# A change to a kernel

A Trainium2 kernel in Tile. Each change is traced through the code before it is run; then its result is given, and at the end why.

## The inputs

From the reference program:

~~~python
kernel_name = 'mk_hybrid_d1_jaxref_r8_64bb93'
~~~

The reference program's inputs, by name, type and shape:

~~~text
L0_attn_a_x: float32 [8, 512, 128]
L0_attn_a_Wq: float32 [128, 128]
L0_attn_a_Wk: float32 [128, 128]
L0_attn_a_Wv: float32 [128, 128]
L0_attn_a_Wb: float32 [16, 128]
L0_attn_a_Wo: float32 [128, 128]
L0_attn_a_conv_q: float32 [128, 4]
L0_attn_a_conv_k: float32 [128, 4]
L0_attn_a_conv_v: float32 [128, 4]
L0_attn_a_o_norm_w: float32 [8]
L0_attn_b_Wq: float32 [128, 128]
L0_attn_b_Wk: float32 [128, 128]
L0_attn_b_Wv: float32 [128, 128]
L0_attn_b_Wo: float32 [128, 128]
L0_attn_b_bo: float32 [128]
L0_ffn_Wg: float32 [128, 8]
L0_ffn_W1: float32 [8, 128, 256]
L0_ffn_W2: float32 [8, 256, 128]
~~~

## The kernel

This version passes the check below. Parts that the changes do not touch are left out, as marked.

~~~python
from contextlib import ExitStack
import concourse.bass as bass
import concourse.tile as tile
from concourse import mybir
from concourse.masks import make_identity
from concourse._compat import with_exitstack
F32 = mybir.dt.float32
BF16 = mybir.dt.bfloat16
I32 = mybir.dt.int32
AF = mybir.ActivationFunctionType
ALU = mybir.AluOpType
AX = mybir.AxisListType
PSUM = bass.MemoryType.PSUM
DRAM = bass.MemoryType.DRAM
P = 128
NH = 16
HD = 8
NB = 8
CH = 64
HB = 4
NE = 8
NF = 256
NBK = 15
V1 = HD + 1
TK = 4
SUB = 4
LANES = 4
LEAD = 4
WTS = 4
GENERAL = 5
SETS = 3
AHEAD = 8
# ... lines 33 to 35 left out
ATT_A_EPS = 1e-6
# ... lines 37 to 39 left out
class Event:
    at = None
class Weaver:
# ... lines 43 to 45 left out
        self.now, self.on, self.lag = 0.0, None, 0.0
        self.live = []
        self.rank = 0
    def took(self, engine, us, lag=0.1, table=None, lands=0.0):
        start = max(self.clock.get(engine, 0.0), self.now if engine == self.on else self.seen())
        if table and table != self.table:
            self.table = table
            start += 1.3
        self.clock[engine] = start + us
        self.now, self.on, self.lag = start + us + lands, engine, lag
    def seen(self):
        return self.now + self.lag
    def goes_on(self, at):
        if at > self.seen():
            self.now, self.on, self.lag = at, None, 0.0
    def spawn(self, stream, rank=None):
        ended = Event()
        def run():
            yield from stream
            ended.at = self.seen()
        state = self.now, self.on, self.lag
        self.live.append([state, self.rank if rank is None else rank, run(), None])
        return ended
# ... lines 69 to 92 left out
class Slots:
    def __init__(self, weaver, pool, shape, key, n, held=None):
        self.weaver, self.pool, self.shape, self.key, self.held = weaver, pool, shape, key, held
        self.free = [(0.0, i) for i in range(n)]
        self.freed = Event()
        self.taken = {}
    def take(self, name):
        while not self.free:
            yield self.freed
        at, i = min(self.free)
        self.free.remove((at, i))
        self.weaver.goes_on(at)
        if self.held:
            t = self.held[i]
        else:
            t = self.pool.tile(self.shape, F32, tag=f"{self.key}{i}", name=f"{self.key}_{name}")
        self.taken[id(t)] = t, i
        return t
    def give(self, t):
        _, i = self.taken.pop(id(t))
        self.free.append((self.weaver.seen(), i))
        self.freed.at = self.weaver.seen()
        self.freed = Event()
class Timed:
    def __init__(self, weaver, engine, key):
        self.weaver, self.engine, self.key = weaver, engine, key
# ... lines 119 to 169 left out
):
    nc = tc.nc
    B, T, D = x.shape
    NCH = T // CH
    ND = NH * HD
    const = ctx.enter_context(tc.tile_pool(name="const", bufs=1))
    dram = ctx.enter_context(tc.tile_pool(name="dram", bufs=2, space=DRAM))
    xp = ctx.enter_context(tc.tile_pool(name="xp", bufs=LEAD + 2))
    work = ctx.enter_context(tc.tile_pool(name="work", bufs=1))
    small = ctx.enter_context(tc.tile_pool(name="small", bufs=1))
    pair = ctx.enter_context(tc.tile_pool(name="pair", bufs=2))
    slots = ctx.enter_context(tc.tile_pool(name="slots", bufs=1))
    ps = ctx.enter_context(tc.tile_pool(name="ps", bufs=1, space=PSUM))
    factors = ps.tile([P, 2, 2, SUB, TK, HD], F32, name="factors")
    weaver = Weaver()
    spawn = weaver.spawn
    pe = Timed(weaver, nc.tensor, "PE")
# ... lines 187 to 189 left out
    sp = Timed(weaver, nc.sync, "SP")
# ... lines 191 to 198 left out
    wg = const.tile([P, NE + 1], F32, name="wg")
    nc.scalar.dma_start(wg[:, 0:NE], f_wg)
    nc.vector.memset(wg[:, NE:], 1.0 / D)
    w12 = dram.tile([NE, P, 2 * NF], F32, name="w12", bufs=1)
    wb = const.tile([P, 3 * D], F32, name="wb")
    wob = const.tile([P, D], F32, name="wob")
    bob = const.tile([P, D], F32, name="bob")
# ... lines 206 to 210 left out
    nc.vector.tensor_scalar(woa, woa, onw, None, ALU.mult)
# ... lines 212 to 217 left out
    hmask = const.tile([P, ND + NH], F32, name="hmask")
    nc.gpsimd.memset(hmask, 1.0)
    for lo, w in ((0, HD), (ND, 1)):
        hm = hmask[:, lo : lo + NH * w].rearrange("p (h e) -> p h e", e=w)
        nc.gpsimd.affine_select(
            out=hm, in_=hm, compare_op=ALU.is_ge, fill=0.0, base=0,
            pattern=[[-HD, NH], [0, w]], channel_multiplier=1,
        )
        nc.gpsimd.affine_select(
            out=hm, in_=hm, compare_op=ALU.is_ge, fill=0.0, base=HD - 1,
            pattern=[[HD, NH], [0, w]], channel_multiplier=-1,
# ... lines 229 to 232 left out
    earlier = const.tile([P, P], BF16, name="earlier")
# ... lines 234 to 236 left out
    helds = [const.tile([P, HB + 1, NE], BF16, name=f"held_{i}") for i in range(SETS)]
    rows_by_expert = [
        [dram.tile([NBK * P, D], F32, name=f"{way}_{i}", bufs=1) for way in ("there", "back")]
        for i in range(SETS)
    ]
    def blocks(rows):
        return rows.rearrange("(i p) d -> p i d", p=P)
    mhalf = const.tile([P, HB], F32, name="mhalf")
    nc.gpsimd.memset(mhalf, -0.5)
    wc = const.tile([P, 3, 4, D], F32, name="wc")
    late = const.tile([P, NB, 3], F32, name="late")
    nc.gpsimd.memset(late, 0.0)
    sbd = const.tile([P, NB, ND + NH], F32, name="sbd")
# ... lines 250 to 267 stand in the diff
        )
        nc.gpsimd.memset(ones, 1.0)
        nc.gpsimd.memset(below, 0.0)
        for e in range(1, NE + 1):
            nc.gpsimd.memset(below[:, e, 0:e], 1.0)
        for i in range(NBK):
# ... lines 274 to 313 stand in the diff
            yield "PE"
            pe.transpose(pt[:, 0:P], wa[:, s * D : (s + 1) * D], ident)
            wT = yield from ys.take(f"wT_{s}")
            wT4 = wT.rearrange("p b t -> p (b t)").rearrange("p (k d) -> p k d", k=4)
            for k in range(4):
                yield "DVE"
                dve.tensor_scalar(wT4[:, k], pt[:, 0:P], cw[:, s, k : k + 1], None, ALU.mult)
            banks.give(pt)
            pt = yield from banks.take(f"wc_{s}")
            yield "PE"
            for k in range(4):
                pe.transpose(pt[:, k * P : (k + 1) * P], wT4[:, k], ident)
            yield "ACT"
            act.copy(wc[:, s].rearrange("p k d -> p (k d)"), pt)
            banks.give(pt)
            ys.give(wT)
    def centred(w, n, name):
        pt = yield from banks.take(f"cw_{name}")
        yield "PE"
        pe.matmul(pt[:, 0:n], centre, w, start=True, stop=True)
        yield "ACT"
        act.copy(w, pt[:, 0:n])
        banks.give(pt)
    xts = {}
    done = {}
    def fired(*key):
        return done.setdefault(key, Event())
    def fire(*key):
        fired(*key).at = weaver.seen()
    def all_of(events):
        for e in events:
            yield e
    def layer_norm(xt, name, tag):
        st = small.tile([P, HB, 6], F32, tag="st" + tag, name=f"st_{name}")
        mv = small.tile([P, HB, 2], F32, tag="mv" + tag, name=f"mv_{name}")
        for j in range(HB):
            yield "DVE"
            dve.bn_stats(st[:, j, :], xt[:, j, :])
            dve.bn_aggr(mv[:, j, :], st[:, j, :])
        rs = small.tile([P, 2, HB], F32, tag="rs" + tag, name=f"rs_{name}")
        yield "POOL"
        pool.tensor_scalar(rs[:, 0], mv[:, :, 1], LN_EPS, None, ALU.add)
# ... lines 356 to 359 left out
        xn = work.tile([P, HB, D], F32, tag="xn" + tag, name=f"xn_{name}")
# ... lines 361 to 367 left out
    def inverse_deviation(xt, mean, name, tag):
# ... lines 369 to 377 left out
        dve.tensor_tensor(rs, rs, ss, ALU.add)
        yield "POOL"
        pool.tensor_scalar(rs, rs, LN_EPS, None, ALU.add)
        pool.tensor_tensor(rs, rs, mhalf, ALU.pow)
        weaver.took("POOL", 0.8)
        return rs
    def transposed(src, dst, name, n=HB):
        pt = yield from banks.take(f"pt_{name}")
        yield "PE"
# ... lines 387 to 389 left out
        act.copy(dst[:, 0 : n * P], pt[:, 0 : n * P])
        banks.give(pt)
    def in_units(dram, c, i):
        return dram[:, c * CH : (c + 1) * CH, :].rearrange("(j i) t d -> i t j d", i=2)[i]
    NS = CH // TK
    ready = {}
    resident = []
    def prepare(c):
        n = f"a{c}"
        scr = dram.tile([3, NB, NH * HD, CH], F32, tag="scr", name=f"scr_{c}")
        scb = dram.tile([NB, NH, CH], F32, tag="scb", name=f"scb_{c}")
        xt = xp.tile([P, HB, D], F32, tag="x", name=f"x_{n}")
        xts[c] = xt
        yield "SP"
        for i in range(2):
            sp.dma_start(xt[i * CH : (i + 1) * CH], in_units(x, c, i))
        xn = yield from layer_norm(xt, n, "a")
        xnT = work.tile([P, NB, CH + 3], F32, tag="xnTa", name=f"xnT_{n}")
        pt = yield from banks.take(f"pt_{n}")
        yield "PE"
        for j in range(HB):
            pe.transpose(pt[:, j * P : (j + 1) * P], xn[:, j, :], ident)
        yield "ACT"
        act.copy(xnT[:, :, 0:3], late)
        act.copy(xnT[:, :, 3:], pt.rearrange("p (b t) -> p b t", b=NB))
        banks.give(pt)
        if c + 1 < NCH:
            yield "ACT"
            act.copy(late, xnT[:, :, CH:])
        qk = pair.tile([P, 2, HD, CH], F32, tag="qk", name=f"qk_{c}", bufs=1)
# ... lines 420 to 426 stand in the diff
            bt = yield from ys.take(f"bt_{n}")
            yield "PE"
            pe.matmul(pb[:NH, :], wa[:, 3 * D :], xnT[:, :, 3:], start=True, stop=True)
            yield "exp"
            act.activation(
                bt[:NH], pb[:NH, :].rearrange("p (b t) -> p b t", b=NB), AF.Tanh, scale=0.5
            )
            banks.give(pb)
            yield "SP"
            sp.dma_start(scb.rearrange("b h t -> h b t"), bt[:NH])
            ys.give(bt)
# ... lines 438 to 443 stand in the diff
                pe.matmul(
                    pp, wc[:, s, k, :], xnT[:, :, k : k + CH], start=(k == 0), stop=(k == 3)
                )
            y = yield from ys.take(f"{n}_{s}")
            yield "silu"
            act.activation(y, pp.rearrange("p (b t) -> p b t", b=NB), AF.Silu)
            banks.give(pp)
            yield "SP"
            sp.dma_start(scr[s].rearrange("b c t -> c b t"), y)
            ys.give(y)
            yield "SP"
            sp.dma_start(
                qk[:, s] if s < 2 else vv, scr[s].rearrange("b (h d) t -> (b h) d t", d=HD)
# ... lines 457 to 475 stand in the diff
        yield "DVE"
# ... lines 477 to 490 stand in the diff
            br.unsqueeze(1).to_broadcast([P, HD, CH]), ALU.mult,
        )
        steps = "p (s i) d -> p s i d"
# ... lines 494 to 502 stand in the diff
        yield "DVE"
        dve.tensor_reduce(kk[:, 0:NP], pr, AX.X, ALU.add)
        yield "DVE"
        dve.tensor_tensor(
            w01, W2[:, :, 0, :], kk[:, 0:NP].unsqueeze(2).to_broadcast([P, NP, 2 * HD]), ALU.mult
# ... lines 508 to 514 stand in the diff
                pr[:, :, i], k4[:, :, 0:2, :],
                W4[:, :, 2 + i, 0:HD].unsqueeze(2).to_broadcast([P, NS, 2, HD]), ALU.mult,
            )
# ... lines 518 to 539 stand in the diff
            yield "DVE"
            dve.tensor_reduce(qks, pq, AX.X, ALU.add)
        products = spawn(of_q())
# ... lines 543 to 550 stand in the diff
            if c >= LEAD + 2:
                yield fired("out", c - LEAD - 2)
# ... lines 553 to 569 stand in the diff
            weaver.now -= 2.6
        weaver.now += 8.0
        yield from all_of([spawn(centred(flat[e][:, 0:NF], NF, f"w1_{e}")) for e in range(NE)])
        resident.extend(flat)
        fire("resident")
    oTs = {}
    def projections(c, g, Wp):
        pj = yield from pjs.take(f"{c}_{g}")
        Wk = factors[:, g % 2, 0]
        def values():
            yield "ACT"
            act.copy(Wk, Wp[:, g * SUB : (g + 1) * SUB, :, 0:HD])
            yield "ACT"
            act.copy(pj[:, :, :, :, HD], Wp[:, g * SUB : (g + 1) * SUB, :, HD:])
        return pj, Wk, spawn(values(), -50)
    def recurring():
        after = yield from sts.take("0_0")
        nc.vector.memset(after[:, 0, TK], 0.0)
        for c in range(NCH):
            yield 10 * c - 5
            yield fired("ready", c)
# ... lines 591 to 597 stand in the diff
            next_pj, next_Wk, next_values = yield from projections(c, 0, Wp)
            for g in range(NS // SUB):
                s0 = g * SUB
                st = after
                last = c + 1 == NCH and g + 1 == NS // SUB
                if not last:
                    after = yield from sts.take(f"{c}_{g + 1}")
                pj = next_pj
                yield next_values
                Wk = next_Wk
                vg = factors[:, g % 2, 1]
                if g + 1 < NS // SUB:
                    next_pj, next_Wk, next_values = yield from projections(c, g + 1, Wp)
                for s in range(SUB):
                    S = st[:, s, TK]
                    yield "DVE"
                    dve.tensor_tensor(
                        pj[:, s, :, :, 0:HD],
                        S.unsqueeze(1).to_broadcast([P, TK, HD, HD]),
                        Wk[:, s].unsqueeze(2).to_broadcast([P, TK, HD, HD]),
                        ALU.mult,
                    )
                    yield "DVE"
                    dve.tensor_reduce(vg[:, s], pj[:, s], AX.X, ALU.add)
                    yield "DVE"
                    dve.tensor_tensor(
                        st[:, s, 0:TK],
                        vg[:, s].unsqueeze(3).to_broadcast([P, TK, HD, HD]),
                        knp[:, s0 + s].unsqueeze(2).to_broadcast([P, TK, HD, HD]),
                        ALU.mult,
                    )
                    terms = st[:, s].rearrange("p i m d -> p m d i")
                    yield "DVE"
                    if s + 1 < SUB or last:
                        dve.tensor_reduce(st[:, s + 1, TK], terms, AX.X, ALU.add)
                    else:
# ... lines 634 to 647 stand in the diff
                            yield "POOL"
                            pool.tensor_tensor(
                                po[:, j], st[:, i : i + SUB, TK],
                                qnp[:, s0 : s0 + SUB, 2 * i + j, :].unsqueeze(2)
                                .to_broadcast([P, SUB, HD, HD]),
                                ALU.mult,
                            )
                        yield "DVE"
                        dve.tensor_reduce(
                            op[:, s0 : s0 + SUB, 2 * i : 2 * i + 2, :]
                            .rearrange("p s j m -> p j s m"),
# ... lines 659 to 674 stand in the diff
            qk[:, 0:2].rearrange("p i s -> p s i").unsqueeze(3).to_broadcast([P, NS, 2, HD]),
            ALU.mult,
        )
# ... lines 678 to 683 stand in the diff
        yield "ACT"
        act.activation(so, o, AF.Square)
        rms = pair.tile([P, CH], F32, tag="rms", name=f"rms_{c}", bufs=1)
        yield "DVE"
        dve.tensor_reduce(rms, so, AX.X, ALU.add)
        dve.scalar_tensor_tensor(rms, nrm[:, 0], ATT_A_EPS * HD * HD, rms, ALU.mult, ALU.add)
        yield "sqrt"
        act.activation(rms, rms, AF.Sqrt, scale=1.0 / HD)
        yield "DVE"
        dve.reciprocal(rms, rms)
        on = pair.tile([P, HD, CH], F32, tag="so", name=f"on_{c}", bufs=1)
# ... lines 695 to 704 stand in the diff
        fire("delta", c)
    def all_experts(xt, xnT, wk, hots, name, tag, m_):
        cb = small.tile([P, HB, NE], F32, tag="base" + tag, name=f"cb_{name}")
        yield "DVE"
        dve.tensor_tensor(
            hots, hots, wk.unsqueeze(3).to_broadcast([P, 2, HB, NE]), ALU.mult
        )
        dve.tensor_tensor(
            cb, hots[:, 0], hots[:, 1], ALU.add
        )
        scaled = {}
        scw = dram.tile([NE, HB * P], F32, tag="scw", name=f"scw_{name}")
        def spread():
            pt = yield from banks.take(f"pw_{name}")
            yield "PE"
            pe.transpose(pt[0 : HB * NE, 0:P], cb.rearrange("p b e -> p (b e)"), ident)
            cT = small.tile([HB * NE, P], F32, tag="cT", name=f"cT_{name}", bufs=2)
            yield "ACT"
            act.copy(cT, pt[0 : HB * NE, 0:P])
            banks.give(pt)
            yield "SP"
            for b in range(HB):
                sp.dma_start(
                    scw[:, b * P : (b + 1) * P], cT[b * NE : (b + 1) * NE]
                )
                last = weaver.now
                weaver.now -= 2.6
            weaver.now = last
        def expert(e):
            if e < 2:
                xs = yield from m_.take(f"xs_{name}_{e}")
                yield "POOL"
                pool.tensor_tensor(xs, xt, cb[:, :, e : e + 1].to_broadcast([P, HB, D]), ALU.mult)
                xsT = yield from wts.take(f"xsT_{name}_{e}")
                yield from transposed(xs, xsT, f"{name}_{e}")
                m_.give(xs)
            else:
                yield spreading
                xsT = yield from wts.take(f"xsT_{name}_{e}")
                yield "SP"
                sp.dma_start(xsT, scw[e : e + 1].to_broadcast([P, HB * P]))
                yield "POOL"
# ... lines 747 to 750 left out
        py = yield from long_banks.take(f"py_{name}")
        summed = None
        for i in range(2 * NE):
# ... lines 754 to 756 left out
            ph = yield from banks.take(f"ph_{name}_{i}")
            hT = yield from hTs.take(f"{name}_{i}")
# ... lines 759 to 776 left out
            summed = spawn(second())
# ... lines 778 to 791 left out
    def moe(xt, name, tag):
# ... lines 793 to 797 left out
        xd, yd = rows_by_expert[own]
        held, m_ = helds[own], ms[own]
# ... lines 800 to 806 left out
        shape = [P, HB, NE]
# ... lines 808 to 894 left out
        up = small.tile([P, NE], F32, tag="up" + tag, name=f"up_{name}")
# ... lines 896 to 912 left out
        rows = small.tile([P, 2 * HB], I32, tag="rows" + tag, name=f"rows_{name}")
        loaded, turns = {}, {}
        def weights():
# ... lines 916 to 925 left out
            for i in range(NBK):
# ... lines 927 to 929 left out
                wt = yield from wts.take(f"{name}_{i}")
                yield "SP"
                now = weaver.now
# ... lines 933 to 940 left out
        for k in range(2):
            for at in range(HB):
                yield fired("weighed", name, k, at)
                yield "POOL"
                sent = pool.indirect_dma_start(
                    out=xd,
                    out_offset=bass.IndirectOffsetOnAxis(ap=rows[:, k * HB + at : k * HB + at + 1], axis=0),
# ... lines 948 to 957 left out
        weaver.now = there
        xsTs_ = {}
        def sorted_rows(g):
# ... lines 961 to 964 left out
            xsT = yield from xsTs.take(f"{name}_{g}")
# ... lines 966 to 970 left out
        for g in range(0, NBK, 4):
            n = min(4, NBK - g)
            yield turned[g]
            xsT = xsTs_[g]
            py = yield from long_banks.take(f"py_{name}_{g}")
            def pair_of(h, m):
                for j in range(m):
                    yield fired("loaded", name, g + h + j)
                ph = yield from banks.take(f"ph_{name}_{g}_{h}")
                yield "PE"
                for j in range(m):
                    for f in range(2):
                        at = (2 * j + f) * P
                        pe.matmul(
                            ph[:, at : at + P], loaded[g + h + j][:, f * P : (f + 1) * P],
                            xsT[:, (h + j) * P : (h + j + 1) * P], start=True, stop=True,
                        )
                hT = yield from hTs.take(f"{name}_{g}_{h}")
                yield "ACT"
                act.activation(hT[:, 0 : 2 * m * P], ph[:, 0 : 2 * m * P], AF.Relu)
                banks.give(ph)
                yield "PE"
                for j in range(m):
                    for f in range(2):
                        at = (2 * j + f) * P
                        pe.matmul(
                            py[:, (h + j) * P : (h + j + 1) * P], hT[:, at : at + P],
                            loaded[g + h + j][:, NF + f * D : NF + (f + 1) * D],
                            start=(f == 0), stop=(f == 1),
                        )
                hTs.give(hT)
                for j in range(m):
                    wts.give(loaded[g + h + j])
                    ahead[own].give(turns[g + h + j])
            pairs = [spawn(pair_of(h, min(2, n - h))) for h in range(0, n, 2)]
            yield from all_of(pairs)
            xsTs.give(xsT)
            if g + 8 < NBK:
                turned[g + 8] = spawn(sorted_rows(g + 8))
            def put(g=g, n=n, py=py):
                yb = yield from ybs.take(f"{name}_{g}")
                yield "ACT"
                act.copy(yb[:, 0:n, :], py[:, 0 : n * P].rearrange("p (b d) -> p b d", b=n))
                long_banks.give(py)
                yield "SP"
                sp.dma_start(blocks(yd)[:, g : g + n, :], yb[:, 0:n, :])
                ybs.give(yb)
# ... lines 1018 to 1033 stand in the diff
        yield "PE"
        for j in range(HB):
            pe.matmul(po[:, j * D : (j + 1) * D], lhsT[:, j], w, start=True, stop=True)
        yield "DVE"
        dve.tensor_tensor(xt, xt, po.rearrange("p (b d) -> p b d", b=HB), ALU.add)
        banks.give(po)
    def attend(c, j, xnT, rs, nrs, att):
        n = f"b{c}_{j}"
        ph = yield from phs.take(n)
        v1 = yield from vs.take(n)
        mn = yield from mns.take(n)
        pp = yield from banks.take(f"pp_{n}")
        yield "PE"
        pe.matmul(pp[:, 0 : 3 * D], xnT[:, j * P : (j + 1) * P], wb, start=True, stop=True)
        yield "ACT"
        act.activation(mn, pp[:, 0 : 2 * D], AF.Relu, scale=nrs[:, j : j + 1])
        act.activation(pp[:, 0 : 2 * D], pp[:, 0 : 2 * D], AF.Relu, scale=rs[:, j : j + 1])
        yield "exp"
        act.activation(mn, mn, AF.Exp, scale=-1.0)
        act.mul(v1[:, 0:ND], pp[:, 2 * D : 3 * D], rs[:, j : j + 1])
        yield "DVE"
        dve.tensor_tensor(ph, pp[:, 0 : 2 * D], mn, ALU.add)
        banks.give(pp)
        mns.give(mn)
        kv = yield from kvs.take(n)
        yield "POOL"
        pool.tensor_tensor(
            kv,
            ph[:, D:].rearrange("p (h d) -> p h d", d=HD).unsqueeze(2)
            .to_broadcast([P, NH, HD, HD]),
            v1[:, 0:ND].rearrange("p (h e) -> p h e", e=HD).unsqueeze(3)
            .to_broadcast([P, NH, HD, HD]),
            ALU.mult,
        )
        kvf = kv.rearrange("p h e d -> p (h e d)")
        qs = yield from qss.take(n)
        q = ph[:, 0:D].rearrange("p (h d) -> p h d", d=HD)
        nh = NH // 2
        def by_q(g):
            pc = yield from banks.take(f"pc_{n}_{g}")
            yield "PE"
# ... lines 1075 to 1092 left out
        both = [spawn(by_q(g)) for g in range(2)]
        multiplied = both + [spawn(by_q_itself())]
        if c > 0:
            qT = yield from qTs.take(n)
            turned = spawn(turn())
        yield from all_of(both)
        kvs.give(kv)
        yield from all_of(multiplied)
        nd = yield from nds.take(n)
        yield "DVE"
        dve.tensor_reduce(nd, qs.rearrange("p (m d) -> p m d", d=HD), AX.X, ALU.add)
        qss.give(qs)
        dn = yield from dns.take(n)
        if c > 0:
            yield turned
            yield fired("state", c - 1, j)
            pS = yield from banks.take(f"pS_{n}")
            yield "PE"
            for i in range(2):
                pe.matmul(
                    pS[i * CH : (i + 1) * CH, 0 : ND + NH], qT[:, i * CH : (i + 1) * CH],
                    sbd[:, 2 * j + i, :], start=True, stop=True,
                )
            qTs.give(qT)
            yield "DVE"
            dve.scalar_tensor_tensor(
                dn, nd[:, ND:], ATT_B_EPS, pS[:, ND : ND + NH], ALU.add, ALU.add
            )
            dve.tensor_tensor(nd[:, 0:ND], nd[:, 0:ND], pS[:, 0:ND], ALU.add)
            banks.give(pS)
        else:
            yield "DVE"
            dve.scalar_tensor_tensor(dn, nd[:, ND:], ATT_B_EPS, nd[:, ND:], ALU.add, ALU.max)
        yield "DVE"
        dve.reciprocal(dn, dn)
        dve.tensor_tensor(
            att[:, j, :].rearrange("p (h d) -> p h d", d=HD),
            nd[:, 0:ND].rearrange("p (h d) -> p h d", d=HD),
            dn.unsqueeze(2).to_broadcast([P, NH, HD]), ALU.mult,
        )
        nds.give(nd)
# ... lines 1134 to 1139 stand in the diff
                    yield "PE"
# ... lines 1141 to 1159 stand in the diff
        spawn(keep())
    def linear_attention(c, xt, tag):
        n = f"b{c}"
        xnT_ = yield from xns.take(f"xnT_{n}")
        xnT = xnT_.rearrange("p b d -> p (b d)")
        yield from transposed(xt, xnT, n)
        pm = yield from banks.take(f"pm_{n}")
        yield "PE"
        for j in range(HB):
            pe.matmul(
                pm[:, j : j + 1], xnT[:, j * P : (j + 1) * P], wg[:, NE:], start=True, stop=True
            )
        mean = small.tile([P, HB], F32, tag="mean" + tag, name=f"mean_{n}")
        yield "DVE"
        dve.tensor_copy(mean, pm[:, 0:HB])
        banks.give(pm)
        rs = yield from inverse_deviation(xt, mean, n, tag)
        nrs = small.tile([P, HB], F32, tag="nrs" + tag, name=f"nrs_{n}")
        yield "DVE"
        dve.tensor_scalar(nrs, rs, -1.0, None, ALU.mult)
        def biased():
            yield "POOL"
            pool.tensor_tensor(xt, xt, bob.unsqueeze(1).to_broadcast([P, HB, D]), ALU.add)
        bias = spawn(biased())
        att = yield from xns.take(f"att_{n}")
        yield from all_of([spawn(attend(c, j, xnT, rs, nrs, att)) for j in range(HB)])
        yield from transposed(att, xnT, f"t_{n}")
        xns.give(att)
        yield bias
        yield from add_projected(xt, xnT_, wob, n)
        xns.give(xnT_)
    def layers(lane):
        for c in range(lane, NCH, LANES):
            tag = "ABCD"[lane]
            yield 10 * c
            yield fired("delta", c)
            xt = xts[c]
            yield from add_projected(xt, oTs[c], woa, f"a{c}")
            fire("added", c)
            yield from moe(xt, f"f{c}", tag)
            yield from linear_attention(c, xt, tag)
# ... lines 1201 to 1212 left out
def kernel(**inputs):
# ... lines 1214 to 1235 left out
    for name, v in laid.items():
        v = _np.ascontiguousarray(v)
        arrays[f"in_{name}_dram"] = v
        args.append(nc.dram_tensor(f"in_{name}_dram", v.shape, _mybir.dt.from_np(v.dtype), kind="ExternalInput").ap())
    for i, (shape, dtype) in enumerate(_OUTS):
        dt = _mybir.dt.from_np(_np.dtype(dtype))
        args.append(nc.dram_tensor(f"out_{i}_dram", shape, dt, kind="ExternalOutput").ap())
# ... lines 1243 to 1246 left out
~~~

## The check

Each version is built for the chip and then run in the instruction-level simulator with its race detector on. The run must end, and the outputs must be finite and agree with the reference within bounds. A version can fail by a data race, a semaphore race, a deadlock, NaN or inf, wrong values, a read of memory that it has not written, or a refusal by the build. The simulator fills memory that was never written with NaN and refuses most reads of bytes that still belong to an earlier tile. Tile gives a tile its slot at its first write; tiles of one tag take their slots in the order in which the code first writes them, while other ready work may be reordered; a deadlock over slots is found when the kernel is built. The race detector takes semaphore waits and drains, with what follows from them, as order. Queue order serves between TensorE's matmuls and transposes, except in the row-tile case below; on another engine it does not order a compute instruction's write after an earlier compute instruction's read, whatever the distance. It also counts as data races, when nothing orders them, two engines on one PSUM bank and 32-partition quadrant, reads included; two matmuls from different row tiles of one tiling mode into one bank and quadrant; and two Pool instructions in which different Q7 cores both read or both write the same 16 partitions, the cores being counted from each operand's start partition. A wait on an engine's compute instruction covers its earlier compute instructions. Most reads of SBUF or PSUM bytes last written under another tensor's name are refused, padding included.

## Change 1, to the kernel above

~~~diff
--- before.py
+++ after.py
@@ -250,18 +250,41 @@
     v1s = [const.tile([P, ND + NH], F32, name=f"v1_{i}") for i in range(3)]
     for i in range(3):
         nc.gpsimd.memset(v1s[i][:, ND:], 1.0)
-    def load_later_weights():
-        for half in range(2):
-            es = slice(half * NE // 2, (half + 1) * NE // 2)
-            nc.scalar.dma_start(w12[es, :, 0:NF], f_w1[es])
-            for f in range(2):
-                nc.scalar.dma_start(
-                    w12[es, :, NF + f * D : NF + (f + 1) * D], f_w2[es, f * P : (f + 1) * P, :]
-                )
-        nc.scalar.dma_start(wb, b_wT)
-        nc.scalar.dma_start(wob, b_woT)
-        nc.scalar.dma_start(bob, b_bo.to_broadcast([P, D]))
-        nc.gpsimd.memset(earlier, 1.0)
+    def held_in(n, shape, key, pool_=slots):
+        return Slots(weaver, pool_, shape, key, n)
+    banks = held_in(GENERAL, [P, 512], "s", ps)
+    long_banks = held_in(7 - GENERAL, [P, 512], "y", ps)
+    ys = held_in(4, [P, NB, CH], "y")
+    sts = held_in(2, [P, SUB + 1, TK + 1, HD, HD], "st")
+    pjs = held_in(2, [P, SUB, TK, HD, V1], "pj")
+    pos = held_in(2, [P, 2, SUB, HD, HD], "po")
+    mns = held_in(2, [P, 2 * D], "mn")
+    phs = held_in(3, [P, 2 * D], "ph")
+    vs = Slots(weaver, None, None, "v", 3, v1s)
+    kvs = held_in(2, [P, NH, HD, HD], "kv")
+    qss = held_in(1, [P, (NH + 2) * HD * HD], "qs")
+    qTs = held_in(2, [P, P], "qT")
+    nds = held_in(2, [P, ND + NH], "nd")
+    dns = held_in(2, [P, NH], "dn")
+    ups = held_in(1, [P, 2, ND + NH], "up")
+    xsTs = held_in(3, [P, HB * P], "xsT")
+    hTs = held_in(3, [P, HB * P], "hT")
+    ybs = held_in(2, [P, HB, D], "yb")
+    xns = held_in(LANES + 1, [P, HB, D], "xn")
+    ms = [held_in(3, [P, HB, D], f"m{i}") for i in range(SETS)]
+    wts = held_in(SETS * WTS, [P, 2 * NF], "wt")
+    ahead = [Slots(weaver, None, None, "ahead", AHEAD, list(range(AHEAD))) for _ in range(SETS)]
+    sets = Slots(weaver, None, None, "set", SETS, list(range(SETS)))
+    def loading_later_weights():
+        for w, by in ((wb, b_wT), (wob, b_woT), (bob, b_bo.to_broadcast([P, D]))):
+            yield "SP"
+            sp.dma_start(w, by)
+        fire("wb")
+        zero = yield from ms[0].take("zero")
+        yield "POOL"
+        pool.memset(zero, 0.0)
+        yield "POOL"
+        pool.memset(earlier, 1.0)
         nc.gpsimd.affine_select(
             out=earlier, in_=earlier, compare_op=ALU.is_gt, fill=0.0, base=0, pattern=[[1, P]],
             channel_multiplier=-1,
@@ -274,40 +297,23 @@
             nc.gpsimd.memset(first[:, i, :], float(P * i))
         for held in helds:
             nc.gpsimd.memset(held[:, HB, :], 0.0)
-        zero = slots.tile([P, 4 * D], F32, tag="m00", name="zero")
-        nc.gpsimd.memset(zero, 0.0)
+        for half in range(2):
+            es = slice(half * NE // 2, (half + 1) * NE // 2)
+            for to, by in [(slice(0, NF), f_w1[es])] + [
+                (slice(NF + f * D, NF + (f + 1) * D), f_w2[es, f * P : (f + 1) * P, :])
+                for f in range(2)
+            ]:
+                yield "SP"
+                sp.dma_start(w12[es, :, to], by)
+                weaver.took("SP", 1.5)
         for xd, _ in rows_by_expert:
             for g in range(0, NBK, 4):
                 n = min(4, NBK - g)
-                nc.scalar.dma_start(
-                    blocks(xd)[:, g : g + n, :],
-                    zero[:, 0 : n * D].rearrange("p (i d) -> p i d", i=n),
-                )
-    def held_in(n, shape, key, pool_=slots):
-        return Slots(weaver, pool_, shape, key, n)
-    banks = held_in(GENERAL, [P, 512], "s", ps)
-    long_banks = held_in(7 - GENERAL, [P, 512], "y", ps)
-    ys = held_in(2, [P, NB, CH], "y")
-    sts = held_in(2, [P, SUB + 1, TK + 1, HD, HD], "st")
-    pjs = held_in(2, [P, SUB, TK, HD, V1], "pj")
-    pos = held_in(2, [P, 2, SUB, HD, HD], "po")
-    mns = held_in(2, [P, 2 * D], "mn")
-    phs = held_in(3, [P, 2 * D], "ph")
-    vs = Slots(weaver, None, None, "v", 3, v1s)
-    kvs = held_in(2, [P, NH, HD, HD], "kv")
-    qss = held_in(1, [P, (NH + 2) * HD * HD], "qs")
-    qTs = held_in(2, [P, P], "qT")
-    nds = held_in(2, [P, ND + NH], "nd")
-    dns = held_in(2, [P, NH], "dn")
-    ups = held_in(2, [P, ND + NH], "up")
-    xsTs = held_in(3, [P, HB * P], "xsT")
-    hTs = held_in(3, [P, HB * P], "hT")
-    ybs = held_in(2, [P, HB, D], "yb")
-    xns = held_in(LANES + 1, [P, HB, D], "xn")
-    ms = [held_in(3, [P, HB, D], f"m{i}") for i in range(SETS)]
-    wts = held_in(SETS * WTS, [P, 2 * NF], "wt")
-    ahead = [Slots(weaver, None, None, "ahead", AHEAD, list(range(AHEAD))) for _ in range(SETS)]
-    sets = Slots(weaver, None, None, "set", SETS, list(range(SETS)))
+                yield "SP"
+                sp.dma_start(blocks(xd)[:, g : g + n, :], zero[:, 0:n, :])
+                weaver.now -= 2.6
+        weaver.now += 2.6
+        ms[0].give(zero)
     def weights_of_taps():
         for s in range(3):
             pt = yield from banks.take(f"wa_{s}")
@@ -420,7 +426,7 @@
         vv = pair.tile([P, HD, CH], F32, tag="vv", name=f"vv_{c}", bufs=1)
         be = pair.tile([P, CH], F32, tag="be", name=f"be_{c}", bufs=1)
         kq = pair.tile([P, 2, CH, HD], F32, tag="kq", name=f"kq_{c}")
-        sq = pair.tile([P, 2, CH, HD], F32, tag="t8", name=f"sq_{c}", bufs=1)
+        sq = [pair.tile([P, CH, HD], F32, tag=f"t8{s}", name=f"sq_{c}_{s}", bufs=1) for s in range(2)]
         nrm = pair.tile([P, 2, CH], F32, tag="nrm", name=f"nrm_{c}")
         def beta():
             pb = yield from banks.take(f"pb_{n}")
@@ -438,6 +444,7 @@
             yield "SP"
             sp.dma_start(be, scb.rearrange("b h t -> (b h) t"))
         def convolved(s):
+            yield tapped[0]
             pp = yield from banks.take(f"pp_{n}_{s}")
             for k in range(4):
                 yield "PE"
@@ -457,19 +464,21 @@
             )
             if s < 2:
                 yield "ACT"
-                act.activation(sq[:, s].rearrange("p t d -> p d t"), qk[:, s], AF.Square)
+                act.activation(sq[s].rearrange("p t d -> p d t"), qk[:, s], AF.Square)
                 weaver.took("ACT", 0.55)
                 yield "ACT"
                 act.copy(kq[:, s].rearrange("p t d -> p d t"), qk[:, s])
                 weaver.took("ACT", 0.55)
-        landed = [spawn(beta())] + [spawn(convolved(s)) for s in (1, 0, 2)]
+        landed = [spawn(convolved(1)), spawn(convolved(2)), spawn(beta()), spawn(convolved(0))]
         qn, kn = kq[:, 0], kq[:, 1]
-        for e in landed[1:3]:
-            yield e
-        yield "DVE"
-        dve.tensor_reduce(nrm, sq, AX.X, ALU.add)
-        yield "DVE"
-        dve.tensor_scalar(nrm, nrm, ATT_A_EPS * ATT_A_EPS, None, ALU.max)
+        def norms(s):
+            yield landed[0 if s else 3]
+            yield "DVE"
+            dve.tensor_reduce(nrm[:, s], sq[s], AX.X, ALU.add)
+            yield "DVE"
+            dve.tensor_scalar(nrm[:, s], nrm[:, s], ATT_A_EPS * ATT_A_EPS, None, ALU.max)
+        of_queries = spawn(norms(0))
+        yield from norms(1)
         rk = pair.tile([P, CH], F32, tag="rk", name=f"rk_{c}", bufs=1)
         yield "sqrt"
         act.activation(rk, nrm[:, 1], AF.Sqrt, scale=4.0)
@@ -477,14 +486,14 @@
         dve.reciprocal(rk, rk)
         br = pair.tile([P, CH], F32, tag="br", name=f"br_{c}", bufs=1)
         nbr = pair.tile([P, CH], F32, tag="nbr", name=f"nbr_{c}", bufs=1)
-        yield landed[0]
+        yield landed[2]
         yield "DVE"
         dve.scalar_tensor_tensor(br, be, 1.0, rk, ALU.add, ALU.mult)
         dve.scalar_tensor_tensor(nbr, br, -2.0, rk, ALU.mult, ALU.mult)
         yield "DVE"
         W = pair.tile([P, CH, 2 * HD], F32, tag="W", name=f"W_{c}")
         dve.tensor_tensor(W[:, :, 0:HD], kn, nbr.unsqueeze(2).to_broadcast([P, CH, HD]), ALU.mult)
-        yield landed[3]
+        yield landed[1]
         yield "DVE"
         dve.tensor_tensor(
             W[:, :, HD:].rearrange("p t m -> p m t"), vv,
@@ -494,9 +503,9 @@
         W4, k4, q4 = (t.rearrange(steps, i=TK) for t in (W, kn, qn))
         W2, k2 = (t.rearrange(steps, i=2) for t in (W, kn))
         NP = CH // 2
-        spare = pair.tile([P, 2 * CH, HD], F32, tag="t8", name=f"spare_{c}", bufs=1)
-        w01 = spare[:, 0:CH].rearrange("p t d -> p (t d)").rearrange("p (s d) -> p s d", s=NP)
-        pr = spare[:, CH : CH + NP]
+        spare = pair.tile([P, CH, HD], F32, tag="t81", name=f"spare_{c}", bufs=1)
+        w01 = spare.rearrange("p t d -> p (t d)").rearrange("p (s d) -> p s d", s=NP)
+        pr = spare[:, 0:NP]
         kk = pair.tile([P, CH], F32, tag="kk", name=f"kk_{c}", bufs=1)
         yield "DVE"
         dve.tensor_tensor(pr, W2[:, :, 1, 0:HD], k2[:, :, 0, :], ALU.mult)
@@ -508,7 +517,7 @@
         )
         yield "DVE"
         dve.tensor_tensor(W2[:, :, 1, :], W2[:, :, 1, :], w01, ALU.add)
-        pr = spare[:, 0:CH].rearrange("p (s i j) d -> p s i j d", i=2, j=2)
+        pr = spare.rearrange("p (s i j) d -> p s i j d", i=2, j=2)
         for i in range(2):
             yield "DVE"
             dve.tensor_tensor(
@@ -518,22 +527,20 @@
         kk2 = kk.rearrange("p (s i j) -> p s i j", i=2, j=2)
         yield "DVE"
         dve.tensor_reduce(kk2, pr, AX.X, ALU.add)
-        taken = [
-            spare[:, i * CH : (i + 1) * CH].rearrange("p (s i w) d -> p s i (w d)", i=2, w=2)
-            for i in range(2)
-        ]
+        taken = spare.rearrange("p (s i w) d -> p s i (w d)", i=2, w=2)
         for j in range(2):
-            yield "POOL"
-            pool.tensor_tensor(
-                taken[j], W4[:, :, j, :].unsqueeze(2).to_broadcast([P, NS, 2, 2 * HD]),
+            yield "DVE"
+            dve.tensor_tensor(
+                taken, W4[:, :, j, :].unsqueeze(2).to_broadcast([P, NS, 2, 2 * HD]),
                 kk2[:, :, :, j].unsqueeze(3).to_broadcast([P, NS, 2, 2 * HD]), ALU.mult,
             )
-        for j in range(2):
-            yield "DVE"
-            dve.tensor_tensor(W4[:, :, 2:4, :], W4[:, :, 2:4, :], taken[j], ALU.add)
+            yield "DVE"
+            dve.tensor_tensor(W4[:, :, 2:4, :], W4[:, :, 2:4, :], taken, ALU.add)
         qks = pair.tile([P, TK, NS], F32, tag="qk0", name=f"qk0_{c}")
         def of_q():
-            pq = spare[:, 0:CH].rearrange("p (i s) d -> p i s d", i=TK)
+            yield of_queries
+            pq = pair.tile([P, CH, HD], F32, tag="t80", name=f"pq_{c}", bufs=1)
+            pq = pq.rearrange("p (i s) d -> p i s d", i=TK)
             for to, i, j in ((0, 0, 0), (1, 1, 1), (2, 1, 0), (3, 2, 3)):
                 yield "POOL"
                 pool.tensor_tensor(pq[:, to], q4[:, :, i, :], k4[:, :, j, :], ALU.mult)
@@ -543,8 +550,9 @@
         ready[c] = W4, k4, q4, nrm, qks
         fire("ready", c)
         yield products
+    tapped = []
     def preparing():
-        yield spawn(weights_of_taps())
+        tapped.append(spawn(weights_of_taps()))
         for c in range(NCH):
             if c >= 2:
                 yield fired("recurred", c - 2)
@@ -553,17 +561,21 @@
             yield 10 * c - 15
             yield from prepare(c)
             if c == 0:
-                load_later_weights()
-                spawn(centred(wg[:, 0:NE], NE, "wg"))
-                spawn(centred(wb, 3 * D, "wb"))
+                spawn(loading_later_weights(), 5)
+                def centring():
+                    yield from centred(wg[:, 0:NE], NE, "wg")
+                    yield fired("wb")
+                    yield from centred(wb, 3 * D, "wb")
+                spawn(centring(), 5)
         flat = [wc[:, s].rearrange("p k d -> p (k d)") for s in range(3)]
         for i in range(2):
             t = yield from ys.take(f"w{i}")
             flat.append(t.rearrange("p b t -> p (b t)"))
         t = pair.tile([P, 2, HD, CH], F32, tag="qk", name="wqk", bufs=1)
         flat += [t[:, i].rearrange("p d t -> p (d t)") for i in range(2)]
-        t = pair.tile([P, 2 * CH, HD], F32, tag="t8", name="w8", bufs=1)
-        flat += [t[:, i * CH : (i + 1) * CH].rearrange("p t d -> p (t d)") for i in range(2)]
+        for i in range(2):
+            t = pair.tile([P, CH, HD], F32, tag=f"t8{i}", name=f"w8{i}", bufs=1)
+            flat.append(t.rearrange("p t d -> p (t d)"))
         for e in range(NE):
             yield "SP"
             sp.dma_start(flat[e][:, 0 : 2 * NF], w12[e])
@@ -591,7 +603,7 @@
             if c >= 3:
                 yield fired("added", c - 3)
             Wp, knp, qnp, nrm, qk = ready.pop(c)
-            vn = pair.tile([P, NS, TK, HD], F32, tag="vn", name=f"vn_{c}", bufs=1)
+            vns = []
             o = pair.tile([P, CH, HD], F32, tag="o", name=f"o_{c}")
             op = o.rearrange("p (s i) m -> p s i m", i=TK)
             summed = []
@@ -634,14 +646,21 @@
                         dve.tensor_reduce(after[:, 0, TK], terms, AX.X, ALU.add)
                 pjs.give(pj)
                 def outputs(
-                    st=st, c=c, g=g, s0=s0, op=op, qnp=qnp, vn=vn, vg=vg,
+                    st=st, c=c, g=g, s0=s0, op=op, qnp=qnp, vns=vns, vg=vg,
                     copied=None if last else after
                 ):
+                    def keep():
+                        weaver.goes_on(weaver.now + 2.0)
+                        if c > 0:
+                            yield fired("vn", c - 1)
+                        if not vns:
+                            vns.append(pair.tile([P, NS, TK, HD], F32, tag="vn", name=f"vn_{c}", bufs=1))
+                        yield "ACT"
+                        act.copy(vns[0][:, s0 : s0 + SUB], vg)
+                    kept = spawn(keep())
                     if copied is not None:
-                        yield "ACT"
-                        act.copy(st[:, SUB, TK], copied[:, 0, TK])
-                    yield "ACT"
-                    act.copy(vn[:, s0 : s0 + SUB], vg)
+                        yield "POOL"
+                        pool.tensor_copy(st[:, SUB, TK], copied[:, 0, TK])
                     def output(i):
                         po = yield from pos.take(f"{c}_{g}_{i}")
                         for j in range(2):
@@ -659,16 +678,19 @@
                             po, AX.X, ALU.add,
                         )
                         pos.give(po)
-                    yield from all_of([spawn(output(i)) for i in range(2)])
+                    yield from all_of([spawn(output(i)) for i in range(2)] + [kept])
                     sts.give(st)
                 summed.append(spawn(outputs(), -50))
             fire("recurred", c)
             fire("tail", c)
-            spawn(ending(c, vn, o, op, nrm, qk, summed), -99)
-    def ending(c, vn, o, op, nrm, qk, summed):
-        oc = pair.tile([P, NS, TK, HD], F32, tag="oc", name=f"oc_{c}", bufs=1)
+            spawn(ending(c, vns, o, op, nrm, qk, summed), -99)
+    def ending(c, vns, o, op, nrm, qk, summed):
         by = [qk[:, i].unsqueeze(2).to_broadcast([P, NS, HD]) for i in range(TK)]
         yield from all_of(summed)
+        if c > 0:
+            yield fired("delta", c - 1)
+        vn = vns[0]
+        oc = pair.tile([P, NS, TK, HD], F32, tag="so", name=f"oc_{c}", bufs=1)
         yield "DVE"
         dve.tensor_tensor(
             oc[:, :, 0:2, :], vn[:, :, 0:2, :],
@@ -678,6 +700,7 @@
         yield "DVE"
         dve.scalar_tensor_tensor(oc[:, :, 2, :], vn[:, :, 3, :], -1.0, by[3], ALU.mult, ALU.mult)
         dve.tensor_tensor(oc[:, :, 3, :], vn[:, :, 0, :], by[2], ALU.mult)
+        fire("vn", c)
         dve.tensor_tensor(oc[:, :, 1, :], oc[:, :, 1, :], oc[:, :, 3, :], ALU.add)
         dve.tensor_tensor(op[:, :, 0:3, :], op[:, :, 0:3, :], oc[:, :, 0:3, :], ALU.add)
         so = pair.tile([P, CH, HD], F32, tag="so", name=f"so_{c}", bufs=1)
@@ -695,10 +718,12 @@
         dve.tensor_tensor(
             on.rearrange("p m t -> p t m"), o, rms.unsqueeze(2).to_broadcast([P, CH, HD]), ALU.mult
         )
+        if c >= 2:
+            yield fired("added", c - 2)
         sco = dram.tile([NB, NH * HD, CH], F32, tag="sco", name=f"sco_{c}")
         yield "SP"
         sp.dma_start(sco.rearrange("b (h m) t -> (b h) m t", m=HD), on)
-        oT = work.tile([P, NB, CH], F32, tag="oT", name=f"oT_{c}", bufs=3)
+        oT = work.tile([P, NB, CH], F32, tag="oT", name=f"oT_{c}", bufs=2)
         yield "SP"
         sp.dma_start(oT, sco.rearrange("b c t -> c b t"))
         oTs[c] = oT.rearrange("p (j i) t -> p j (i t)", i=2)
@@ -1018,16 +1043,22 @@
             stored.append(spawn(put()))
         yield from all_of(stored)
         for k in range(2):
+            g = yield from m_.take(f"g_{name}_{k}")
             for at in range(HB):
                 yield "POOL"
                 pool.indirect_dma_start(
-                    out=xt[:, at, :], out_offset=None, in_=yd,
+                    out=g[:, at, :], out_offset=None, in_=yd,
                     in_offset=bass.IndirectOffsetOnAxis(ap=rows[:, k * HB + at : k * HB + at + 1], axis=0),
-                    compute_op=ALU.add,
                 )
                 back = weaver.now
                 weaver.now -= 3.0
-        weaver.now = back
+            def add(g=g, back=back):
+                weaver.goes_on(back)
+                yield "DVE"
+                dve.tensor_tensor(xt, xt, g, ALU.add)
+                m_.give(g)
+            added = spawn(add())
+        yield added
         sets.give(own)
     def add_projected(xt, lhsT, w, name):
         po = yield from banks.take(f"po_{name}")
@@ -1134,6 +1165,8 @@
         dns.give(dn)
         def keep():
             if c + 1 < NCH:
+                sb = sbd[:, 2 * j : 2 * j + 2, :]
+                up = sb if c == 0 else (yield from ups.take(n))
                 for i in range(2):
                     rows = slice(i * CH, (i + 1) * CH)
                     pu = yield from banks.take(f"pu_{n}_{i}")
@@ -1141,19 +1174,13 @@
                     pe.matmul(
                         pu[:, 0 : ND + NH], ph[rows, D:], v1[rows], start=True, stop=True
                     )
-                    sb = sbd[:, 2 * j + i, :]
-                    if c == 0:
-                        yield "DVE"
-                        dve.tensor_tensor(sb, pu[:, 0 : ND + NH], hmask, ALU.mult)
-                        banks.give(pu)
-                    else:
-                        up = yield from ups.take(f"{n}_{i}")
-                        yield "DVE"
-                        dve.tensor_tensor(up, pu[:, 0 : ND + NH], hmask, ALU.mult)
-                        banks.give(pu)
-                        yield "POOL"
-                        pool.tensor_tensor(sb, sb, up, ALU.add)
-                        ups.give(up)
+                    yield "DVE"
+                    dve.tensor_tensor(up[:, i], pu[:, 0 : ND + NH], hmask, ALU.mult)
+                    banks.give(pu)
+                if c > 0:
+                    yield "DVE"
+                    dve.tensor_tensor(sb, sb, up, ALU.add)
+                    ups.give(up)
                 fire("state", c, j)
             phs.give(ph)
             vs.give(v1)
~~~

### Trace

1. Hunks in order.
 - Setup: `load_later_weights` becomes the generator `loading_later_weights`; the slot sets move above it; `ys` 2 to 4; `ups` from two `[P, 144]` to one `[P, 2, 144]`; `zero` comes from `ms[0]`; its DMAs go to SP.
 - `prepare`: `sq` split over tags `t80`/`t81`; `convolved` yields `tapped[0]`; `landed` reordered; `norms(s)`; `spare` halved in `t81`; `taken` single, on DVE; `pq` in `t80`.
 - `preparing`: taps spawned, not awaited; `centring`; `w8` as two tiles.
 - `recurring`: `vns` lazy, inner `keep` for `vn`, carry copy on POOL.
 - `ending`: `oc` joins tag `so`; events `vn`, `delta`, `added`; `oT` bufs 3 to 2.
 - `moe`: gather into `g`, then DVE add.
 - `attend.keep`: both halves in one `up`, one DVE add.

2. Space. `ys` adds 2 x 2 KiB. Tag `oc` leaves (16*4*8*4 = 2 KiB) and one `oT` buffer leaves (8*64*4 = 2 KiB). `t8` of 4 KiB becomes two of 2 KiB; `ups` stays at 1152 bytes. Net growth is zero. PSUM stays 5 + 2 + `factors` (2*2*4*4*8 = 512 fp32, one bank) = 8 banks.

3. Does halving `spare` let live values overlap? `pr = spare[:, 0:NP]` lies inside `w01` (32 x 16 = 512 elements, all of `spare`). Order: `pr` written, reduced into `kk[:, 0:NP]`, then `w01` written, added into W2, then the second `pr` written for i = 0, 1, reduced into `kk2`, then `taken` j = 0 written and added, then j = 1. Each value is consumed before the next write, and no read meets an unwritten byte. Both products read rows 0 and 1 of W4 while the adds alter rows 2:4, so interleaving changes no value.

4. Order within `t80`/`t81`. `sq[1]` is last read in `yield from norms(1)`, before `spare` is written. `sq[0]` is read in `norms(0)`, and `of_q` starts with `yield of_queries` before writing `pq`. `yield products` closes the chunk before the next `sq`. `pq` is fully written by `to` = 0..3.

5. Indices of `landed`: 0 is k, 1 is v, 2 is beta, 3 is q. `landed[0 if s else 3]`, `landed[2]` for `be` and `landed[1]` for `vv` agree. Is q emitted before `output` reads `qnp`? `fire("ready", c)` no longer follows q explicitly. For c = 0, q runs beside k and v, and between lie sqrt, reciprocal, some fifteen DVE operations on W, and then a 16-operation first group before the first `pool.tensor_tensor(po...)`. The margin is in modelled time, not in an event; it stays a residual risk. For later chunks `preparing` runs ahead.

6. Taps. `convolved` yields `tapped[0]` before taking a bank, so `wc` is emitted first. `weights_of_taps` holds a `ys` slot while waiting for a bank; `beta` holds a bank while waiting for `ys`. With 4 `ys` slots and at most one `wT`, no cycle forms.

7. Delayed `vn` copy: can `vg` = `factors[:, g % 2, 1]` be overwritten first? `outputs` gives `st` only after `[kept]`. `sts` has 2 slots. At g = 0, `st` is A and `after` is B; at g = 1 the take needs A, so `kept(0)` precedes even g = 1, and `vg` of parity 0 is rewritten at g = 2. At a chunk boundary (c+1, 0) takes the slot of (c, 3). In the last chunk the last group takes nothing, but it writes parity 1 and its predecessor's take already waited for g = 1's output. Closed by `sts.give(st)` after `all_of(... + [kept])`.

8. Does that gate form a cycle? kept(c, 0) waits for `vn` c-1, fired in `ending(c-1)` after its outputs and `delta` c-2, which waits for `added` c-4. `recurring(c)` already waits for `added` c-3. Outputs (c-1, 3) need only `copied[:, 0, TK]`, already emitted. Nothing points to a later chunk. Lazy creation after `yield fired("vn", c - 1)` puts the first write of `vn_c` after the last read of `vn_{c-1}`: `fire("vn", c)` follows the `oc[:, :, 3, :]` product.

9. Tag `so`: `oc_c`, `so_c`, `on_c`. `oc` is last read by the `op` add, before ACT writes `so`; `so` is reduced into `rms` before `on`; `oc_{c+1}` waits for `delta` c, fired after the DMA that reads `on`. `oT` with 2 buffers: the write of `oT_c` follows `yield fired("added", c - 2)`, fired after `oTs[c - 2]` was read. Both close.

10. POOL carry copy: `sts` is SBUF, so the Trainium skill's bar on GpSimd and PSUM is not touched. The following POOL product reads the same partitions in the same core, and Tile adds the wait. `vg` in PSUM is still read by ACT.

11. Emission order of the late loads. Tile orders by program order, so readers of `earlier`, `held`, `w12`, `xd`, `wb`, `bob` must be emitted later. `earlier` through `held` follow the POOL yields together. `w12` is six DMAs of roughly 4 us, the zeroing twelve short ones: about 40 to 45 us after `prepare(0)`. Lane 0 first needs 16 steps of 4 DVE operations (about 25 us), then `ending` with two DMAs (about 15 us), then the projection, layer norm and routing before any scatter or weight load. Readers come later by an estimated 20 us. `wb` has an event for its centring, and `attend` follows the whole `moe`. The weaver's choosing loop is left out, so this remains an estimate.

12. Gather. `g` gets all four `at` rows before `tensor_tensor(xt, xt, g)`. Only the k = 1 `add` is yielded; could the k = 0 add be emitted after it? Both want DVE at equal rank and k = 0 has the earlier `back`, so it goes first. `yd` is written in all 15 blocks. `m_` has 3 slots; at most two are held here, plus a transient `zero` in set 0.

13. `attend.keep`: `up[:, i]` is written for i = 0, 1 from separate banks before the joint add; for c = 0 `up` is `sb`. `state` c-1 was awaited, and `pS` reads `sbd` before `keep` is spawned. A waiter on `ups` holds `ph` and `v1` but no bank, so the single slot makes no cycle. Both SBUF inputs of the DVE add start in partition 0, as the Trainium skill asks for one quadrant.

14. End loads: `flat` has 3 + 2 + 2 + 2 = 9 entries, of which 8 are used; `w81` is never written, so it claims no slot.

15. Weighing: no certain fault. The riskiest new access is the delayed read of `vg`, closed by `sts.give(st)` after `kept`. What remains is the modelled-time order in steps 5 and 11. The forecast is a pass.

Verdict before the run: it passes the check (chance of passing: 74 in 100).

### Result

The version passed the check. It also gave the right result on a Trainium2 chip.

## Why change 1 passed

A near version failed with a data race:

~~~text
PsumBankConflict: PSUM bank conflict (core 0): PE WRITE(s_pu_b0_0_1781) and the earlier PE WRITE(s_pu_b0_0_1781) both use PSUM bank 2, partitions 0-31, and nothing orders them: the earlier instruction is PE instruction #222 and engine PE is only synchronized with PE instructions through #217. PSUM collision: two Tensor Engine matmuls from different row tiles (stationary operands at SBUF partitions 0 and 64, tiling mode 64x128) write the same PSUM bank quadrant (partitions 0-127 and 0-127) without ordering. The PE array runs different row tiles of one tiling mode concurrently; on trn2 this is NRT error 1004 (PSUM_COLLISION) at 4 or more fp32 columns per matmul and silently wrong sums at 1-2 c [cut]
~~~

From that version to this one:

~~~diff
--- before.py
+++ after.py
@@ -1166,21 +1166,17 @@
         def keep():
             if c + 1 < NCH:
-                pu = yield from banks.take(f"pu_{n}")
-                pu2 = pu[:, 0 : 2 * (ND + NH)].rearrange("p (i e) -> p i e", i=2)
-                yield "PE"
+                sb = sbd[:, 2 * j : 2 * j + 2, :]
+                up = sb if c == 0 else (yield from ups.take(n))
                 for i in range(2):
                     rows = slice(i * CH, (i + 1) * CH)
-                    pe.matmul(pu2[:, i], ph[rows, D:], v1[rows], start=True, stop=True)
-                sb = sbd[:, 2 * j : 2 * j + 2, :]
-                own_head = hmask.unsqueeze(1).to_broadcast([P, 2, ND + NH])
-                if c == 0:
+                    pu = yield from banks.take(f"pu_{n}_{i}")
+                    yield "PE"
+                    pe.matmul(
+                        pu[:, 0 : ND + NH], ph[rows, D:], v1[rows], start=True, stop=True
+                    )
                     yield "DVE"
-                    dve.tensor_tensor(sb, pu2, own_head, ALU.mult)
+                    dve.tensor_tensor(up[:, i], pu[:, 0 : ND + NH], hmask, ALU.mult)
                     banks.give(pu)
-                else:
-                    up = yield from ups.take(n)
-                    yield "DVE"
-                    dve.tensor_tensor(up, pu2, own_head, ALU.mult)
-                    banks.give(pu)
+                if c > 0:
                     yield "DVE"
                     dve.tensor_tensor(sb, sb, up, ALU.add)
~~~

The place where the near version broke is `keep` in `attend`. Its two matmuls take `ph[rows, D:]` and `v1[rows]`, with `rows` starting at partition 0 for i = 0 and 64 for i = 1: two row tiles, each writing all 128 output partitions.

The near version took one `pu` and wrote `pu2[:, 0]` and `pu2[:, 1]` into it. That is 288 fp32, inside one 512-fp32 bank, with nothing between the matmuls. The message names this pair of writes on bank 2: stationary operands at 0 and 64, tiling mode 64x128, PE only synchronized through #217 while the earlier write is #222. Disjoint columns do not help.

Here `pu = yield from banks.take(f"pu_{n}_{i}")` stands inside the loop, and `banks.give(pu)` follows the DVE multiply. Two live tiles never share a bank. If the second take gets the slot just given, its matmul must wait for the DVE read of the first tile, which itself waited for the first matmul.

The deciding rule is in the message and in the check, and the Trainium skill's PSUM page has it too: different row tiles of one tiling mode may not write one bank and quadrant at the same time, and queue order does not separate them. The merged DVE add into `sbd` is kept without a shared bank.

The trace in hindsight. The forecast was right, but no step tested row tiles, the hazard the near run shows. Step 13 came nearest.

Step 13, "from separate banks": not assured; they are separate takes, and after `banks.give(pu)` the second may get the same bank. The DVE read then orders it.

Step 8, "need only `copied[:, 0, TK]`": false; those outputs also take `pos` and await `kept`, which for c - 1 > 0 awaits `fired("vn", c - 2)`. That points backward, so no cycle follows.

Step 7 holds on a recount: `sts` has 2 slots and `kept` precedes the give.

Steps 5, 11 and 12 leaned on the weaver's left-out choosing loop; the microsecond figures of step 11 are guesses. The pass settles those order doubts for this build.

To carry over. When a change regroups matmuls of one tiling mode whose stationary operands start at different partitions (here 0 and 64) and which could write one bank and quadrant, check that each writes its own PSUM tile, or that a reader's wait or an explicit drain separates them; disjoint columns and queue order are not enough.
